# A change to a kernel

A Trainium2 kernel in Tile. Each change is traced through the code before it is run; then its result is given, and at the end why.

## The inputs

From the reference program:

~~~python
kernel_name = 'mk_adaln_ffn_d1_seqx_r4_cbbf86'
_drawn_inputs = setup_inputs
def setup_inputs(seed: int=0):
    np.random.seed(seed)
    _w = jnp.asarray
    def _rec_inputs():
        import jax
        import jax.numpy as jnp
        _rk = jax.random.key(seed)
        x = -7.109e-05 + 0.9999 * jax.random.normal(jax.random.fold_in(_rk, 1), (64, 64, 1024), jnp.float32)
        _lenS = 64 - jax.random.randint(jax.random.fold_in(_rk, 7), (64,), 0, max(1, 64 // 4) + 1, jnp.int32)
        _lenS2 = 64 - jax.random.randint(jax.random.fold_in(_rk, 8), (64,), 0, max(1, 64 // 4) + 1, jnp.int32)
        itok_B_0_15 = jax.random.randint(jax.random.fold_in(_rk, 11), (64,), 0, 16, jnp.int32)
        return (x, itok_B_0_15)
    x, itok_B_0_15 = _rec_inputs()
    def _L0_cond_setup():
        import jax, jax.numpy as jnp
        import numpy as np
        B, C, T = (64, 64, 1024)
        S, D = (16, 64)
        key = jax.random.key(seed)
        k1, k2, k3 = jax.random.split(key, 3)
        x = jax.random.normal(k1, (B, C, T), dtype=jnp.float32)
        condition = jax.random.randint(k2, (B,), 0, S, dtype=jnp.int64)
        bound = float(np.sqrt(6.0 / C))
        weights = jax.random.uniform(k3, (S, C, D), dtype=jnp.float32, minval=-bound, maxval=bound)
        return {'x': x, 'condition': condition, 'weights': weights}
    _L0_cond_all = _L0_cond_setup()
    _L0_cond_in = {k: v for k, v in _L0_cond_all.items() if k in ('weights',)}
    del _L0_cond_all
    def _L0_ffn_setup():
        import jax, jax.numpy as jnp
        import numpy as np
        NUM_EXPERTS = 4
        HIDDEN = 1024
        RANK = 8
        ALPHA = 8.0
        SCALE = ALPHA / RANK
        key = jax.random.key(seed)
        ks = jax.random.split(key, 6)
        B, T, H, E, R = (4, 1024, HIDDEN, NUM_EXPERTS, RANK)
        x = jax.random.normal(ks[0], (B, T, H), dtype=jnp.float32)
        W_up = jax.random.normal(ks[1], (H, H), dtype=jnp.float32) / np.sqrt(H)
        gate_w = jax.random.normal(ks[2], (E, H), dtype=jnp.float32) / np.sqrt(H)
        expert_bias = jnp.zeros((E,), dtype=jnp.float32)
        lora_A = jax.random.normal(ks[3], (E, R, H), dtype=jnp.float32) / np.sqrt(H)
        lora_B = jax.random.normal(ks[4], (E, H, R), dtype=jnp.float32) * 0.01
        return {'x': x, 'W_up': W_up, 'gate_w': gate_w, 'expert_bias': expert_bias, 'lora_A': lora_A, 'lora_B': lora_B}
    _L0_ffn_all = _L0_ffn_setup()
    _L0_ffn_in = {k: v for k, v in _L0_ffn_all.items() if k in ('W_up', 'gate_w', 'expert_bias', 'lora_A', 'lora_B')}
    del _L0_ffn_all
    return {'x': x, 'itok_B_0_15': itok_B_0_15, 'L0_cond_weights': _L0_cond_in['weights'], 'L0_ffn_W_up': _L0_ffn_in['W_up'], 'L0_ffn_gate_w': _L0_ffn_in['gate_w'], 'L0_ffn_expert_bias': _L0_ffn_in['expert_bias'], 'L0_ffn_lora_A': _L0_ffn_in['lora_A'], 'L0_ffn_lora_B': _L0_ffn_in['lora_B']}
def setup_inputs(seed=0):
    import zlib
    import numpy as np
    out = dict(_drawn_inputs(seed))
    spreads = {'L0_ffn_expert_bias': (0.0, 0.1)}
    factors = {}
    for name, (base, spread) in spreads.items():
        noise = np.random.default_rng([zlib.crc32(name.encode()), seed]).standard_normal(out[name].shape)
        drawn = base * np.exp(spread * noise) if base else spread * noise
        out[name] = jnp.asarray(drawn.astype(out[name].dtype))
    for name, factor in factors.items():
        out[name] = (out[name] * factor).astype(out[name].dtype)
    return out
~~~

## The kernel

This version passes the check below.

~~~python
from contextlib import ExitStack
import concourse.bass as bass
import concourse.tile as tile
from concourse import mybir
from concourse.masks import make_identity
from concourse._compat import with_exitstack
F32 = mybir.dt.float32
F32R = mybir.dt.float32r
BF16 = mybir.dt.bfloat16
I32 = mybir.dt.int32
ALU = mybir.AluOpType
AX = mybir.AxisListType
P = 128
KC = 8
KH = KC // 2
H = KC * P
E, R = 4, 8
ER = E * R
G = E + ER
NW = G + H
NB = NW // 2
CUT = 264
LEFT = 512 - CUT
COLS = ((0, 354), (354, 354), (708, 352))
WARM = 32
GATE = (("lg", E), ("mx", 1), ("sc", E), ("m2", 1), ("zm", ER))
HALVES = (slice(0, 64), slice(64, 128))
class InOrder:
    def __init__(self, tc, engine):
        self.tc, self.engine = tc, engine
    def __getattr__(self, name):
        fn = getattr(self.engine, name)
        return lambda *a, **k: self.tc.keep_in_program_order(fn(*a, **k))
@with_exitstack
def kernel_body(
    ctx: ExitStack,
    tc: tile.TileContext,
    x: bass.AP,
    xt: bass.AP,
    cond: bass.AP,
    cw: bass.AP,
    w: bass.AP,
    bias: bass.AP,
    lb: bass.AP,
    out: bass.AP,
):
    nc = tc.nc
    NP = x.shape[0]
    NG = NP // 2
    tensor, vector, scalar, pool = (
        InOrder(tc, e) for e in (nc.tensor, nc.vector, nc.scalar, nc.gpsimd)
    )
    cpool = ctx.enter_context(tc.tile_pool(name="const", bufs=1))
    xp = ctx.enter_context(tc.tile_pool(name="xhalf", bufs=6))
    ap = ctx.enter_context(tc.tile_pool(name="a", bufs=4))
    tp = ctx.enter_context(tc.tile_pool(name="t", bufs=10))
    up = ctx.enter_context(tc.tile_pool(name="u", bufs=2))
    yp = ctx.enter_context(tc.tile_pool(name="y", bufs=3))
    wsp = ctx.enter_context(tc.tile_pool(name="wsel", bufs=4))
    sp = ctx.enter_context(tc.tile_pool(name="small", bufs=2))
    psum = ctx.enter_context(tc.tile_pool(name="ps", bufs=1, space=bass.MemoryType.PSUM))
    BLOCKS = ("B11", "B21", "T1", "B22", "T2", "T3", "T4")
    wh = {b: cpool.tile([P, KH, NB], F32R, name=f"h{b}") for b in BLOCKS}
    wl = {b: cpool.tile([P, KH, NB], F32R, name=f"l{b}") for b in BLOCKS}
    raw, As, us, ys, wsel, zs, os_, ts = ({} for _ in range(8))
    def temp(name):
        return tp.tile([P, NB], F32, name=name, tag="t")
    def load_half(i, hf):
        t = raw[i, hf] = xp.tile([P, KH, P], F32, name="xh", tag="xh")
        nc.sync.dma_start(t, xt[i][:, KH * hf : KH * hf + KH])
    def sums(g, name):
        a, b = 2 * g, 2 * g + 1
        t = tp.tile([P, KH, P], F32, name=name, tag="t")
        f, one, two = {
            "S1": (pool.tensor_add, (b, 0), (b, 1)),
            "S2": (pool.tensor_sub, (g, "S1"), (a, 0)),
            "S3": (pool.tensor_sub, (a, 0), (b, 0)),
            "S4": (pool.tensor_sub, (a, 1), (g, "S2")),
        }[name]
        f(t, raw[one], raw[two])
        raw[g, name] = t
    def source(g, name):
        return {
            "A11": (2 * g, 0),
            "A12": (2 * g, 1),
            "A21": (2 * g + 1, 0),
            "A22": (2 * g + 1, 1),
        }.get(name, (g, name))
    def split_a(g, name, k=slice(0, KH)):
        if k.start == 0:
            As[g, name] = [ap.tile([P, KH, P], F32R, name=m, tag=m) for m in ("ah", "al")]
        h, lo = As[g, name]
        src = raw[source(g, name)]
        scalar.copy(h[:, k], src[:, k])
        vector.tensor_sub(lo[:, k], src[:, k], h[:, k].bitcast(F32))
    def load_b(q, k):
        t = raw[q, k] = temp("wraw")
        i, j = int(q[1]) - 1, int(q[2]) - 1
        nc.sync.dma_start(t, w[j][:, KH * i + k])
    def split_b(q, k):
        scalar.copy(wh[q][:, k], raw[q, k])
        vector.tensor_sub(wl[q][:, k], raw[q, k], wh[q][:, k].bitcast(F32))
    def sum_b(q, k, engine=pool):
        t = raw[q, k] = temp(q)
        f, one, two = {
            "T1": (engine.tensor_sub, "B12", "B11"),
            "T3": (engine.tensor_sub, "B22", "B12"),
            "T2": (engine.tensor_add, "T3", "B11"),
            "T4": (engine.tensor_sub, "B21", "T2"),
        }[q]
        f(t, raw[one, k], raw[two, k])
    def chain():
        return psum.tile([P, 1024], F32, name="c", tag="c", bufs=3)
    def product(c, g, a, b, first, hooks):
        h, lo = As[g, a]
        for k in range(KH):
            for o, n in ((c[:, LEFT:512], slice(0, CUT)), (c[:, 512 : LEFT + NB], slice(CUT, NB))):
                for m, (l, r) in enumerate(((h, wh[b]), (h, wl[b]), (lo, wh[b]))):
                    tensor.matmul(
                        o,
                        l[:, k],
                        r[:, k, n],
                        start=first and k == 0 and m == 0,
                        stop=k == KH - 1 and m == 2,
                        skip_group_check=True,
                    )
            for kk, fn, *args in hooks:
                if kk == k:
                    fn(*args)
    def body(c):
        return c[:, LEFT : LEFT + NB]
    def u_tiles(i):
        if i not in us:
            us[i] = [up.tile([P, NW], F32R, name=m, tag=m) for m in ("uh", "ul")]
        return us[i]
    def u_split(i, hf, src, engine):
        n = slice(NB * hf, NB * hf + NB)
        h, lo = u_tiles(i)
        scalar.copy(h[:, n], src)
        engine.tensor_sub(lo[:, n], src, h[:, n].bitcast(F32))
    def u_of(i, hf, c):
        u_split(i, hf, body(c), vector)
    def u_sum(i, hf, c, t):
        s = temp("usum")
        vector.tensor_add(s, body(c), t)
        u_split(i, hf, s, pool)
    def keep(key, c):
        t = ts[key] = temp("t")
        scalar.copy(t, body(c))
    def keep_sum(key, c, t):
        s = ts[key] = temp("t")
        vector.tensor_add(s, body(c), ts[t])
    def load_y(i):
        ys[i] = yp.tile([P, H], F32, name="y", tag="y")
        nc.sync.dma_start(ys[i], x[i])
    def load_cond(i):
        t = wsel[i] = wsp.tile([P, 64], F32, name="wsel")
        pool.indirect_dma_start(
            out=t,
            out_offset=None,
            in_=cw,
            in_offset=bass.IndirectOffsetOnAxis(ap=idx[:, i : i + 1], axis=0),
        )
    def split_cond(i):
        b, t = bd[i % len(bd)], wsel.pop(i)
        for p in HALVES:
            scalar.copy(b[p, 0, p], t[p])
            vector.tensor_sub(b[p, 1, p], t[p], b[p, 0, p].bitcast(F32))
    def place():
        return psum.tile([P, 512], F32, name="o", tag="o", bufs=2)
    def apply(i, j):
        c0, n = COLS[j]
        c = slice(c0, c0 + n)
        b = bd[i % len(bd)]
        uh, ul = us[i]
        o = os_[i, j] = place()
        for m, (l, r) in enumerate(((b[:, 0], uh), (b[:, 1], uh), (b[:, 0], ul))):
            tensor.matmul(
                o[:, :n], l, r[:, c], start=m == 0, stop=m == 2, skip_group_check=True
            )
    def ycols(j):
        c0, n = COLS[j]
        s = G if j == 0 else 0
        return slice(s, n), slice(c0 + s - G, c0 + n - G)
    def gate(i):
        q = os_[i, 0]
        t = {m: sp.tile([P, n], F32, name=m) for m, n in GATE}
        zs[i] = sp.tile([P, 3, ER], F32, name="z3")
        vector.tensor_add(t["lg"], q[:, :E], bias_sb)
        vector.reduce_max(t["mx"], t["lg"], AX.X)
        vector.scalar_tensor_tensor(t["sc"], t["lg"], t["mx"], rank, ALU.is_equal, ALU.mult)
        vector.reduce_max(t["m2"], t["sc"], AX.X)
        vector.scalar_tensor_tensor(
            t["zm"].rearrange("p (e r) -> p e r", e=E),
            t["sc"].unsqueeze(2).to_broadcast([P, E, R]),
            t["m2"],
            q[:, E:G].rearrange("p (e r) -> p e r", e=E),
            ALU.is_equal,
            ALU.mult,
        )
        vector.tensor_copy(zs[i], t["zm"].unsqueeze(1).to_broadcast([P, 3, ER]))
    def turn(i):
        zp = place()
        tensor.transpose(zp[: 3 * ER, :P], zs[i].rearrange("p a b -> p (a b)"), ident)
        zt = zs[i] = sp.tile([3 * ER, P], F32R, name="zt")
        scalar.copy(zt, zp[: 3 * ER, :P])
        p = slice(2 * ER, 3 * ER)
        vector.tensor_sub(zt[p], zp[p, :P], zt[p].bitcast(F32))
    def delta(i, j):
        s, d = ycols(j)
        tensor.matmul(
            os_[i, j][:, s], zs[i], b3[:, d], start=False, stop=True, skip_group_check=True
        )
    def evict(i, j):
        s, d = ycols(j)
        vector.tensor_add(ys[i][:, d], os_.pop((i, j))[:, s], ys[i][:, d])
    def finish(i, j):
        apply(i, j)
        delta(i, j)
        evict(i, j)
    def store(i):
        nc.sync.dma_start(out[i], ys.pop(i))
    warm = cpool.tile([P, P], BF16, name="warm")
    vector.memset(warm, 0.0)
    wps = place()
    for a in range(WARM):
        tensor.matmul(wps[:, :P], warm, warm, start=True, stop=True)
    for i in range(2):
        raw[i, 0] = xp.tile([P, KH, P], F32, name="xh", tag="xh")
    for k in range(KH):
        load_b("B11", k)
        for i in range(2):
            nc.sync.dma_start(raw[i, 0][:, k], xt[i][:, k])
        split_b("B11", k)
        split_a(0, "A11", slice(k, k + 1))
        split_a(0, "A21", slice(k, k + 1))
    cond_sb = cpool.tile([P, NP], I32, name="cond_sb")
    for hf, p in enumerate(HALVES):
        nc.sync.dma_start(cond_sb[p], cond[hf : hf + 1].to_broadcast([64, NP]))
    row = cpool.tile([P, 1], I32, name="row")
    for p in HALVES:
        pool.iota(row[p], pattern=[[0, 1]], base=0, channel_multiplier=1)
    rowf = cpool.tile([P, 1], F32, name="rowf")
    pool.tensor_copy(rowf, row)
    ident = cpool.tile([P, P], F32, name="ident")
    make_identity(nc, ident)
    bd = [cpool.tile([P, 2, P], F32R, name=f"bd{n}") for n in range(4)]
    for b in bd:
        pool.memset(b.bitcast(F32), 0.0)
    rank = cpool.tile([P, E], F32, name="rank")
    for e in range(E):
        pool.memset(rank[:, e : e + 1], float(E - e))
    bias_sb = cpool.tile([P, E], F32, name="bias_sb")
    pool.dma_start(bias_sb, bias.to_broadcast([P, E]))
    idx = cpool.tile([P, NP], I32, name="idx")
    pool.tensor_scalar(idx, cond_sb, 64.0, rowf, ALU.mult, ALU.add)
    for i in range(2):
        load_cond(i)
    for i in range(2):
        load_half(i, 1)
    for k in range(KH):
        load_b("B21", k)
    def first_t1(k):
        sum_b("T1", k, vector)
        split_b("T1", k)
        load_b("B22", k)
    def load_b3():
        b3f = yp.tile([3 * ER, H], F32, name="b3f", tag="y")
        for a in range(3):
            nc.sync.dma_start(b3f[ER * a : ER * a + ER], lb)
        scalar.copy(b3, b3f)
        p = slice(ER, 2 * ER)
        pool.tensor_sub(b3[p], b3f[p], b3[p].bitcast(F32))
    b3 = cpool.tile([3 * ER, H], F32R, name="b3")
    def load_more(k):
        for q in ("B22", "B12", "B11", "B21"):
            load_b(q, k)
    def more_b(k):
        sum_b("T3", k)
        sum_b("T2", k)
        sum_b("T4", k)
        for q in ("T2", "T3", "T4"):
            split_b(q, k)
    c1, c2 = chain(), chain()
    product(c1, 0, "A11", "B11", True, [(0, split_b, "B21", 0), (2, split_a, 0, "A12"), (3, split_b, "B21", 1)])
    keep("t1", c1)
    for k in range(KH):
        load_b("B12", k)
    product(c2, 0, "A21", "B11", True, [(0, split_b, "B21", 2), (1, split_b, "B21", 3), (2, split_a, 0, "A22"), (3, first_t1, 0)])
    keep("tq", c2)
    product(c1, 0, "A12", "B21", False, [(0, first_t1, 1), (2, first_t1, 2), (3, split_cond, 0)])
    u_of(0, 0, c1)
    for i in (3, 2):
        for hf in range(2):
            load_half(i, hf)
    product(c2, 0, "A22", "B21", False, [(0, first_t1, 3), (1, split_b, "B22", 0), (2, split_b, "B22", 1), (3, apply, 0, 0)])
    u_of(1, 0, c2)
    load_y(0)
    c3 = chain()
    product(c3, 0, "A11", "T1", True, [(0, gate, 0), (1, split_b, "B22", 2), (2, split_b, "B22", 3), (3, split_cond, 1)])
    load_b3()
    load_y(1)
    load_more(0)
    load_cond(2)
    product(c3, 0, "A12", "B22", False, [(0, turn, 0), (1, apply, 1, 0), (1, sums, 1, "S1"), (1, sums, 1, "S2"), (2, more_b, 0)])
    u_sum(0, 1, c3, ts["t1"])
    load_more(1)
    load_cond(3)
    c1 = chain()
    product(c1, 0, "A21", "T1", True, [(0, delta, 0, 0), (0, evict, 0, 0), (0, gate, 1), (1, more_b, 1)])
    load_more(2)
    product(c1, 0, "A22", "B22", False, [(0, turn, 1), (1, finish, 0, 1), (1, finish, 0, 2), (1, store, 0), (2, more_b, 2), (3, split_a, 1, "A11"), (3, delta, 1, 0), (3, evict, 1, 0)])
    u_sum(1, 1, c1, ts["tq"])
    load_more(3)
    def steps(g):
        a, b = 2 * g, 2 * g + 1
        last = g == NG - 1
        first = g == 1
        nxt = not last
        h = [[] for _ in range(7)]
        pa, pb = a - 2, a - 1
        def at(s, k, fn, *args):
            h[s].append((k, fn, *args))
        c = {}
        cp = chains.get(g - 1)
        if first:
            at(0, 0, more_b, 3)
            at(0, 1, split_a, g, "S2")
            at(0, 2, split_a, g, "S1")
            at(0, 3, finish, pb, 1)
            at(1, 0, finish, pb, 2)
            at(1, 0, store, pb)
            at(1, 2, sums, g, "S3")
            at(1, 2, sums, g, "S4")
        else:
            at(0, 0, split_a, g, "S1")
            at(0, 0, lambda: u_sum(pb, 0, cp["c2"], ts["t1"]))
            at(0, 1, turn, pa)
            at(0, 3, delta, pa, 0)
            at(1, 0, evict, pa, 0)
            at(1, 1, finish, pa, 1)
            at(1, 3, finish, pa, 2)
            at(1, 3, store, pa)
            at(2, 0, split_cond, pb)
            at(2, 1, apply, pb, 0)
            at(2, 2, gate, pb)
            at(3, 1, turn, pb)
            at(3, 3, delta, pb, 0)
            at(3, 3, evict, pb, 0)
            at(4, 1, finish, pb, 1)
            at(4, 2, finish, pb, 2)
            at(4, 2, store, pb)
        at(1, 0, lambda: keep("t1", c["c1"]))
        if not last:
            order = [("c1", "A11", "B11"), ("c2", "S2", "T2"), ("c3", "S1", "T1"), ("c1", "A12", "B21"), ("c2", "S3", "T3"), ("c3", "S4", "B22"), ("c2", "A22", "T4")]
            at(1, 1, split_a, g, "A12")
            at(2, 0, lambda: keep_sum("t6", c["c2"], "t1"))
            at(2, 1, split_a, g, "S3")
            at(3, 0, lambda: keep_sum("t5", c["c3"], "t1"))
            at(3, 1, split_a, g, "S4")
            at(4, 0, lambda: u_of(a, 0, c["c1"]))
            at(4, 1, split_a, g, "A22")
            at(5, 0, lambda: u_sum(b, 1, c["c2"], ts["t5"]))
            at(5, 0, split_cond, a)
            at(5, 2, apply, a, 0)
            at(6, 0, lambda: u_sum(a, 1, c["c3"], ts["t6"]))
            at(6, 1, gate, a)
            at(0, 3, load_half, b + 2, 0)
            at(0, 3, load_half, b + 2, 1)
            at(1, 3, load_half, a + 2, 0)
            at(1, 3, load_half, a + 2, 1)
            at(2, 1, load_cond, a + 2)
            at(2, 1, load_cond, b + 2)
            at(3, 1, sums, g + 1, "S1")
            at(3, 2, sums, g + 1, "S2")
            at(5, 1, split_a, g + 1, "A11")
            at(5, 3, sums, g + 1, "S3")
            at(6, 2, split_a, g + 1, "S2")
            at(6, 3, sums, g + 1, "S4")
        else:
            order = [("c1", "A11", "B11"), ("c2", "S2", "T2"), ("c1", "A12", "B21"), ("c2", "S3", "T3"), ("c3", "S1", "T1"), ("c2", "A22", "T4"), ("c3", "S4", "B22")]
            at(0, 1, split_a, g, "A12")
            at(1, 1, split_a, g, "S3")
            at(2, 0, lambda: keep_sum("t6", c["c2"], "t1"))
            at(3, 0, lambda: u_of(a, 0, c["c1"]))
            at(2, 2, split_a, g, "A22")
            at(3, 2, split_a, g, "S4")
            at(4, 0, lambda: keep_sum("t7", c["c2"], "t1"))
            at(4, 0, split_cond, a)
            at(4, 0, split_cond, b)
            at(4, 3, apply, a, 0)
            at(5, 0, lambda: u_sum(b, 1, c["c3"], ts["t7"]))
            at(5, 0, gate, a)
            at(5, 2, turn, a)
            at(5, 3, delta, a, 0)
            at(5, 3, evict, a, 0)
            at(6, 0, lambda: u_sum(b, 0, c["c2"], ts["t1"]))
            at(6, 3, apply, b, 0)
        at(3, 2, load_y, a)
        at(5, 2, load_y, b)
        if not last:
            pass
        chains[g] = c
        seen = set()
        for s, (n, l, r) in enumerate(order):
            if n not in seen:
                c[n] = chain()
            product(c[n], g, l, r, n not in seen, h[s])
            seen.add(n)
        if last:
            u_sum(a, 1, c["c3"], ts["t6"])
            gate(b)
            finish(a, 1)
            turn(b)
            delta(b, 0)
            evict(b, 0)
            finish(b, 1)
            finish(a, 2)
            store(a)
            finish(b, 2)
            store(b)
    chains = {}
    for g in range(1, NG):
        steps(g)
_OUTS = [((64, 64, 1024), 'float32')]
def kernel(**inputs):
    import numpy as _np
    import concourse.bacc as _bacc
    import concourse.tile as _tile
    from concourse import mybir as _mybir
    from concourse.bass_utils import run_bass_kernel_spmd as _run
    a = {n: _np.asarray(v) for n, v in inputs.items()}
    NP = 32
    x = a["x"].reshape(NP, P, KC * P)
    xt = x.reshape(NP, P, KC, P).transpose(0, 3, 2, 1)
    w = _np.concatenate(
        [a["L0_ffn_gate_w"], a["L0_ffn_lora_A"].reshape(ER, KC * P), a["L0_ffn_W_up"]]
    )
    w = w.T.reshape(KC, P, NW).transpose(1, 0, 2)
    arrays = {
        "x": x,
        "xt": xt,
        "cond": a["itok_B_0_15"].reshape(NP, 2).T,
        "cw": a["L0_cond_weights"].reshape(16 * 64, 64),
        **{f"w{j}": w[:, :, NB * j : NB * j + NB] for j in range(2)},
        "bias": a["L0_ffn_expert_bias"].reshape(1, E),
        "lb": a["L0_ffn_lora_B"].transpose(0, 2, 1).reshape(ER, KC * P),
    }
    arrays = {f"in_{n}_dram": _np.ascontiguousarray(v) for n, v in arrays.items()}
    nc = _bacc.Bacc("TRN2", target_bir_lowering=False, num_devices=1)
    args = {
        n: nc.dram_tensor(n, v.shape, _mybir.dt.from_np(v.dtype), kind="ExternalInput").ap()
        for n, v in arrays.items()
    }
    g = lambda n: args[f"in_{n}_dram"]
    y = nc.dram_tensor("out_0_dram", (NP, P, KC * P), F32, kind="ExternalOutput").ap()
    with _tile.TileContext(nc) as tc:
        kernel_body(
            tc, g("x"), g("xt"), g("cond"), g("cw"), [g("w0"), g("w1")], g("bias"), g("lb"), y
        )
    r = _run(nc, [arrays], core_ids=[0])
    return r.results[0]["out_0_dram"].reshape(64, 64, 1024)
~~~

## The check

Each version is built for the chip and then run in the instruction-level simulator with its race detector on. The run must end, and the outputs must be finite and agree with the reference within bounds. A version can fail by a data race, a semaphore race, a deadlock, NaN or inf, wrong values, a read of memory that it has not written, or a refusal by the build. The simulator fills memory that was never written with NaN and refuses most reads of bytes that still belong to an earlier tile. Tile gives a tile its slot at its first write; tiles of one tag take their slots in the order in which the code first writes them, while other ready work may be reordered; a deadlock over slots is found when the kernel is built.

## Change 1, to the kernel above

~~~diff
--- before.py
+++ after.py
@@ -72,10 +72,10 @@
         a, b = 2 * g, 2 * g + 1
         t = tp.tile([P, KH, P], F32, name=name, tag="t")
         f, one, two = {
-            "S1": (pool.tensor_add, (b, 0), (b, 1)),
-            "S2": (pool.tensor_sub, (g, "S1"), (a, 0)),
-            "S3": (pool.tensor_sub, (a, 0), (b, 0)),
-            "S4": (pool.tensor_sub, (a, 1), (g, "S2")),
+            "S1": (vector.tensor_add, (b, 0), (b, 1)),
+            "S2": (vector.tensor_sub, (g, "S1"), (a, 0)),
+            "S3": (vector.tensor_sub, (a, 0), (b, 0)),
+            "S4": (vector.tensor_sub, (a, 1), (g, "S2")),
         }[name]
         f(t, raw[one], raw[two])
         raw[g, name] = t
@@ -100,13 +100,13 @@
     def split_b(q, k):
         scalar.copy(wh[q][:, k], raw[q, k])
         vector.tensor_sub(wl[q][:, k], raw[q, k], wh[q][:, k].bitcast(F32))
-    def sum_b(q, k, engine=pool):
+    def sum_b(q, k):
         t = raw[q, k] = temp(q)
         f, one, two = {
-            "T1": (engine.tensor_sub, "B12", "B11"),
-            "T3": (engine.tensor_sub, "B22", "B12"),
-            "T2": (engine.tensor_add, "T3", "B11"),
-            "T4": (engine.tensor_sub, "B21", "T2"),
+            "T1": (vector.tensor_sub, "B12", "B11"),
+            "T3": (vector.tensor_sub, "B22", "B12"),
+            "T2": (vector.tensor_add, "T3", "B11"),
+            "T4": (vector.tensor_sub, "B21", "T2"),
         }[q]
         f(t, raw[one, k], raw[two, k])
     def chain():
@@ -133,17 +133,17 @@
         if i not in us:
             us[i] = [up.tile([P, NW], F32R, name=m, tag=m) for m in ("uh", "ul")]
         return us[i]
-    def u_split(i, hf, src, engine):
+    def u_split(i, hf, src):
         n = slice(NB * hf, NB * hf + NB)
         h, lo = u_tiles(i)
         scalar.copy(h[:, n], src)
-        engine.tensor_sub(lo[:, n], src, h[:, n].bitcast(F32))
+        vector.tensor_sub(lo[:, n], src, h[:, n].bitcast(F32))
     def u_of(i, hf, c):
-        u_split(i, hf, body(c), vector)
+        u_split(i, hf, body(c))
     def u_sum(i, hf, c, t):
         s = temp("usum")
         vector.tensor_add(s, body(c), t)
-        u_split(i, hf, s, pool)
+        u_split(i, hf, s)
     def keep(key, c):
         t = ts[key] = temp("t")
         scalar.copy(t, body(c))
@@ -166,7 +166,10 @@
         for p in HALVES:
             scalar.copy(b[p, 0, p], t[p])
             vector.tensor_sub(b[p, 1, p], t[p], b[p, 0, p].bitcast(F32))
+    wide = []
     def place():
+        if wide and wide.pop(0):
+            return chain()[:, :512]
         return psum.tile([P, 512], F32, name="o", tag="o", bufs=2)
     def apply(i, j):
         c0, n = COLS[j]
@@ -213,27 +216,37 @@
         )
     def evict(i, j):
         s, d = ycols(j)
-        vector.tensor_add(ys[i][:, d], os_.pop((i, j))[:, s], ys[i][:, d])
+        o = os_.pop((i, j))[:, s]
+        if i >= NP - 2:
+            vector.tensor_add(ys[i][:, d], o, ys[i][:, d])
+            return
+        if j == 0:
+            ys[i] = yp.tile([P, H], F32, name="y", tag="y")
+        scalar.copy(ys[i][:, d], o)
+        if j == 2:
+            pool.dma_start(ys[i], x[i], accum_op=ALU.add)
+            nc.sync.dma_start(out[i], ys.pop(i))
     def finish(i, j):
         apply(i, j)
         delta(i, j)
         evict(i, j)
-    def store(i):
-        nc.sync.dma_start(out[i], ys.pop(i))
     warm = cpool.tile([P, P], BF16, name="warm")
     vector.memset(warm, 0.0)
     wps = place()
     for a in range(WARM):
         tensor.matmul(wps[:, :P], warm, warm, start=True, stop=True)
-    for i in range(2):
-        raw[i, 0] = xp.tile([P, KH, P], F32, name="xh", tag="xh")
+    raw[0, 0] = xp.tile([P, KH, P], F32, name="xh", tag="xh")
     for k in range(KH):
         load_b("B11", k)
-        for i in range(2):
-            nc.sync.dma_start(raw[i, 0][:, k], xt[i][:, k])
+        nc.sync.dma_start(raw[0, 0][:, k], xt[0][:, k])
         split_b("B11", k)
         split_a(0, "A11", slice(k, k + 1))
-        split_a(0, "A21", slice(k, k + 1))
+    load_half(1, 0)
+    for k in range(KH):
+        load_b("B21", k)
+        if k == 0:
+            load_half(0, 1)
+    load_half(1, 1)
     cond_sb = cpool.tile([P, NP], I32, name="cond_sb")
     for hf, p in enumerate(HALVES):
         nc.sync.dma_start(cond_sb[p], cond[hf : hf + 1].to_broadcast([64, NP]))
@@ -254,174 +267,250 @@
     pool.dma_start(bias_sb, bias.to_broadcast([P, E]))
     idx = cpool.tile([P, NP], I32, name="idx")
     pool.tensor_scalar(idx, cond_sb, 64.0, rowf, ALU.mult, ALU.add)
-    for i in range(2):
+    for i in range(4):
         load_cond(i)
-    for i in range(2):
-        load_half(i, 1)
-    for k in range(KH):
-        load_b("B21", k)
-    def first_t1(k):
-        sum_b("T1", k, vector)
-        split_b("T1", k)
-        load_b("B22", k)
+    b3 = cpool.tile([3 * ER, H], F32R, name="b3")
     def load_b3():
         b3f = yp.tile([3 * ER, H], F32, name="b3f", tag="y")
         for a in range(3):
             nc.sync.dma_start(b3f[ER * a : ER * a + ER], lb)
-        scalar.copy(b3, b3f)
+        raw["b3"] = b3f
+    def split_b3():
+        scalar.copy(b3, raw["b3"])
         p = slice(ER, 2 * ER)
-        pool.tensor_sub(b3[p], b3f[p], b3[p].bitcast(F32))
-    b3 = cpool.tile([3 * ER, H], F32R, name="b3")
+        vector.tensor_sub(b3[p], raw["b3"][p], b3[p].bitcast(F32))
+    def make_t1(k):
+        sum_b("T1", k)
+        split_b("T1", k)
+        load_b("B22", k)
     def load_more(k):
         for q in ("B22", "B12", "B11", "B21"):
             load_b(q, k)
     def more_b(k):
         sum_b("T3", k)
         sum_b("T2", k)
+        split_b("T2", k)
+        split_b("T3", k)
         sum_b("T4", k)
-        for q in ("T2", "T3", "T4"):
-            split_b(q, k)
-    c1, c2 = chain(), chain()
-    product(c1, 0, "A11", "B11", True, [(0, split_b, "B21", 0), (2, split_a, 0, "A12"), (3, split_b, "B21", 1)])
-    keep("t1", c1)
-    for k in range(KH):
-        load_b("B12", k)
-    product(c2, 0, "A21", "B11", True, [(0, split_b, "B21", 2), (1, split_b, "B21", 3), (2, split_a, 0, "A22"), (3, first_t1, 0)])
-    keep("tq", c2)
-    product(c1, 0, "A12", "B21", False, [(0, first_t1, 1), (2, first_t1, 2), (3, split_cond, 0)])
-    u_of(0, 0, c1)
-    for i in (3, 2):
-        for hf in range(2):
-            load_half(i, hf)
-    product(c2, 0, "A22", "B21", False, [(0, first_t1, 3), (1, split_b, "B22", 0), (2, split_b, "B22", 1), (3, apply, 0, 0)])
-    u_of(1, 0, c2)
-    load_y(0)
-    c3 = chain()
-    product(c3, 0, "A11", "T1", True, [(0, gate, 0), (1, split_b, "B22", 2), (2, split_b, "B22", 3), (3, split_cond, 1)])
-    load_b3()
-    load_y(1)
-    load_more(0)
-    load_cond(2)
-    product(c3, 0, "A12", "B22", False, [(0, turn, 0), (1, apply, 1, 0), (1, sums, 1, "S1"), (1, sums, 1, "S2"), (2, more_b, 0)])
-    u_sum(0, 1, c3, ts["t1"])
-    load_more(1)
-    load_cond(3)
-    c1 = chain()
-    product(c1, 0, "A21", "T1", True, [(0, delta, 0, 0), (0, evict, 0, 0), (0, gate, 1), (1, more_b, 1)])
-    load_more(2)
-    product(c1, 0, "A22", "B22", False, [(0, turn, 1), (1, finish, 0, 1), (1, finish, 0, 2), (1, store, 0), (2, more_b, 2), (3, split_a, 1, "A11"), (3, delta, 1, 0), (3, evict, 1, 0)])
-    u_sum(1, 1, c1, ts["tq"])
-    load_more(3)
-    def steps(g):
+        split_b("T4", k)
+    def run(g, order, hooks, c):
+        for s, (n, l, r, first) in enumerate(order):
+            if first:
+                c[n] = chain()
+            for kk, fn, *args in hooks[s]:
+                if kk < 0:
+                    fn(*args)
+            product(c[n], g, l, r, first, hooks[s])
+    c = {}
+    def eight(g):
+        a, b = 2 * g, 2 * g + 1
+        h = [[] for _ in range(8)]
+        def at(s, k, fn, *args):
+            h[s].append((k, fn, *args))
+        at(1, -1, lambda: keep("t1", c["1"]))
+        at(2, -1, lambda: keep("tq", c["2"]))
+        at(3, -1, lambda: u_of(a, 0, c["1"]))
+        at(4, -1, lambda: u_of(b, 0, c["2"]))
+        at(6, -1, lambda: u_sum(a, 1, c["3"], ts["t1"]))
+        at(2, 3, split_cond, a)
+        at(3, 3, split_cond, b)
+        at(4, 2, apply, a, 0)
+        at(4, 2, gate, a)
+        at(5, 1, turn, a)
+        at(5, 3, delta, a, 0)
+        at(5, 3, evict, a, 0)
+        at(6, 0, apply, b, 0)
+        at(6, 0, gate, b)
+        at(6, 3, turn, b)
+        at(7, 1, delta, b, 0)
+        at(7, 1, evict, b, 0)
+        at(7, 2, finish, a, 1)
+        at(7, 3, finish, a, 2)
+        if g == 0:
+            at(0, 0, split_a, g, "A21")
+            at(0, 1, split_b, "B21", 0)
+            at(0, 1, split_b, "B21", 1)
+            at(0, 2, split_a, g, "A12")
+            at(0, 3, split_b, "B21", 2)
+            at(0, 3, split_b, "B21", 3)
+            for k in range(KH):
+                at(1, -1, load_b, "B12", k)
+            at(1, 0, split_a, g, "A22")
+            for k in range(3):
+                at(1, k + 1, make_t1, k)
+            at(2, 0, make_t1, 3)
+            at(2, 1, split_b, "B22", 0)
+            at(2, 2, split_b, "B22", 1)
+            for i in (2, 3):
+                at(2, 3, load_half, i, 0)
+            at(3, 0, split_b, "B22", 2)
+            at(3, 1, split_b, "B22", 3)
+            at(3, 2, load_b3)
+            at(3, 3, load_more, 0)
+            at(4, 0, split_b3)
+            for i in (2, 3):
+                at(4, 1, load_half, i, 1)
+            at(5, 2, more_b, 0)
+            at(5, 3, load_more, 1)
+            at(5, 3, split_a, g + 1, "A11")
+            at(6, 2, split_a, g + 1, "A21")
+            at(6, 2, more_b, 1)
+            at(6, 3, load_more, 2)
+            at(7, 0, split_a, g + 1, "A12")
+        else:
+            p = a - 1
+            at(0, -1, lambda: u_sum(p, 1, cs[g - 1]["1"], ts["tq"]))
+            at(0, 0, split_a, g, "A22")
+            at(0, 2, finish, p, 1)
+            at(0, 3, finish, p, 2)
+            at(0, 3, more_b, 2)
+            at(0, 3, load_more, 3)
+            at(2, 0, more_b, 3)
+            for i in (b + 2, a + 2):
+                at(2, 1, load_half, i, 0)
+                at(3, 1, load_half, i, 1)
+            at(4, 3, load_cond, a + 2)
+            at(4, 3, load_cond, b + 2)
+            at(5, 0, sums, g + 1, "S1")
+            at(5, 2, sums, g + 1, "S2")
+            at(5, 3, split_a, g + 1, "A11")
+            at(6, 1, split_a, g + 1, "S2")
+            at(6, 2, sums, g + 1, "S3")
+            at(7, 0, split_a, g + 1, "S1")
+            at(7, 3, sums, g + 1, "S4")
+        run(
+            g,
+            (
+                ("1", "A11", "B11", True),
+                ("2", "A21", "B11", True),
+                ("1", "A12", "B21", False),
+                ("2", "A22", "B21", False),
+                ("3", "A11", "T1", True),
+                ("3", "A12", "B22", False),
+                ("1", "A21", "T1", True),
+                ("1", "A22", "B22", False),
+            ),
+            h,
+            c,
+        )
+        cs[g] = dict(c)
+    def seven(g):
         a, b = 2 * g, 2 * g + 1
         last = g == NG - 1
-        first = g == 1
-        nxt = not last
         h = [[] for _ in range(7)]
         pa, pb = a - 2, a - 1
+        cp = cs[g - 1]
         def at(s, k, fn, *args):
             h[s].append((k, fn, *args))
-        c = {}
-        cp = chains.get(g - 1)
-        if first:
-            at(0, 0, more_b, 3)
-            at(0, 1, split_a, g, "S2")
-            at(0, 2, split_a, g, "S1")
-            at(0, 3, finish, pb, 1)
-            at(1, 0, finish, pb, 2)
-            at(1, 0, store, pb)
-            at(1, 2, sums, g, "S3")
-            at(1, 2, sums, g, "S4")
+        if g == 2:
+            at(0, -1, lambda: u_sum(pb, 1, cp["1"], ts["tq"]))
+            at(0, 2, finish, pb, 1)
+            at(0, 3, finish, pb, 2)
         else:
-            at(0, 0, split_a, g, "S1")
-            at(0, 0, lambda: u_sum(pb, 0, cp["c2"], ts["t1"]))
-            at(0, 1, turn, pa)
-            at(0, 3, delta, pa, 0)
-            at(1, 0, evict, pa, 0)
-            at(1, 1, finish, pa, 1)
-            at(1, 3, finish, pa, 2)
-            at(1, 3, store, pa)
-            at(2, 0, split_cond, pb)
-            at(2, 1, apply, pb, 0)
-            at(2, 2, gate, pb)
-            at(3, 1, turn, pb)
-            at(3, 3, delta, pb, 0)
-            at(3, 3, evict, pb, 0)
-            at(4, 1, finish, pb, 1)
-            at(4, 2, finish, pb, 2)
-            at(4, 2, store, pb)
-        at(1, 0, lambda: keep("t1", c["c1"]))
+            at(0, -1, lambda: u_sum(pb, 0, cp["2"], ts["t1"]))
+            at(0, 1, finish, pa, 1)
+            at(0, 3, finish, pa, 2)
+            at(1, 2, apply, pb, 0)
+            at(1, 2, gate, pb)
+            at(2, 2, turn, pb)
+            at(3, 2, delta, pb, 0)
+            at(3, 2, evict, pb, 0)
+            at(3, 3, finish, pb, 1)
+            at(4, 1, finish, pb, 2)
+        at(1, -1, lambda: keep("t1", c["1"]))
         if not last:
-            order = [("c1", "A11", "B11"), ("c2", "S2", "T2"), ("c3", "S1", "T1"), ("c1", "A12", "B21"), ("c2", "S3", "T3"), ("c3", "S4", "B22"), ("c2", "A22", "T4")]
-            at(1, 1, split_a, g, "A12")
-            at(2, 0, lambda: keep_sum("t6", c["c2"], "t1"))
+            order = (
+                ("1", "A11", "B11", True),
+                ("2", "S2", "T2", True),
+                ("3", "S1", "T1", True),
+                ("1", "A12", "B21", False),
+                ("2", "S3", "T3", False),
+                ("3", "S4", "B22", False),
+                ("2", "A22", "T4", False),
+            )
+            if g > 2:
+                at(0, 2, split_a, g, "S1")
+            at(1, 0, split_a, g, "A12")
+            at(2, 0, lambda: keep_sum("t6", c["2"], "t1"))
             at(2, 1, split_a, g, "S3")
-            at(3, 0, lambda: keep_sum("t5", c["c3"], "t1"))
+            at(2, 2, split_cond, a)
+            at(3, -1, lambda: keep_sum("t5", c["3"], "t1"))
+            at(3, 2, split_a, g, "S4")
+            at(4, -1, lambda: u_of(a, 0, c["1"]))
+            at(4, 2, split_a, g, "A22")
+            at(5, -1, lambda: u_sum(b, 1, c["2"], ts["t5"]))
+            at(5, 0, apply, a, 0)
+            at(5, 0, gate, a)
+            at(6, -1, lambda: u_sum(a, 1, c["3"], ts["t6"]))
+            at(6, 0, turn, a)
+            at(6, 2, delta, a, 0)
+            at(6, 2, evict, a, 0)
+            at(6, 3, split_cond, b)
+            for i in (b + 2, a + 2):
+                at(0, 0, load_half, i, 0)
+                at(1, 0, load_half, i, 1)
+            at(1, 3, load_cond, a + 2)
+            at(3, 1, load_cond, b + 2)
+            at(2, 3, sums, g + 1, "S1")
+            at(3, 3, sums, g + 1, "S2")
+            at(4, 3, sums, g + 1, "S3")
+            at(5, 2, split_a, g + 1, "A11")
+            at(6, 1, split_a, g + 1, "S2")
+            at(6, 3, sums, g + 1, "S4")
+            if g == NG - 2:
+                for i in (a + 2, b + 2):
+                    at(6, 0, load_y, i)
+        else:
+            order = (
+                ("1", "A11", "B11", True),
+                ("2", "S2", "T2", True),
+                ("1", "A12", "B21", False),
+                ("2", "S3", "T3", False),
+                ("3", "S1", "T1", True),
+                ("2", "A22", "T4", False),
+                ("3", "S4", "B22", False),
+            )
+            at(0, 2, split_a, g, "A12")
+            at(1, 0, split_a, g, "S3")
+            at(2, 0, lambda: keep_sum("t6", c["2"], "t1"))
+            at(2, 1, split_a, g, "S1")
+            at(2, 2, split_cond, a)
+            at(3, -1, lambda: u_of(a, 0, c["1"]))
+            at(3, 0, split_a, g, "A22")
             at(3, 1, split_a, g, "S4")
-            at(4, 0, lambda: u_of(a, 0, c["c1"]))
-            at(4, 1, split_a, g, "A22")
-            at(5, 0, lambda: u_sum(b, 1, c["c2"], ts["t5"]))
-            at(5, 0, split_cond, a)
-            at(5, 2, apply, a, 0)
-            at(6, 0, lambda: u_sum(a, 1, c["c3"], ts["t6"]))
-            at(6, 1, gate, a)
-            at(0, 3, load_half, b + 2, 0)
-            at(0, 3, load_half, b + 2, 1)
-            at(1, 3, load_half, a + 2, 0)
-            at(1, 3, load_half, a + 2, 1)
-            at(2, 1, load_cond, a + 2)
-            at(2, 1, load_cond, b + 2)
-            at(3, 1, sums, g + 1, "S1")
-            at(3, 2, sums, g + 1, "S2")
-            at(5, 1, split_a, g + 1, "A11")
-            at(5, 3, sums, g + 1, "S3")
-            at(6, 2, split_a, g + 1, "S2")
-            at(6, 3, sums, g + 1, "S4")
-        else:
-            order = [("c1", "A11", "B11"), ("c2", "S2", "T2"), ("c1", "A12", "B21"), ("c2", "S3", "T3"), ("c3", "S1", "T1"), ("c2", "A22", "T4"), ("c3", "S4", "B22")]
-            at(0, 1, split_a, g, "A12")
-            at(1, 1, split_a, g, "S3")
-            at(2, 0, lambda: keep_sum("t6", c["c2"], "t1"))
-            at(3, 0, lambda: u_of(a, 0, c["c1"]))
-            at(2, 2, split_a, g, "A22")
-            at(3, 2, split_a, g, "S4")
-            at(4, 0, lambda: keep_sum("t7", c["c2"], "t1"))
-            at(4, 0, split_cond, a)
-            at(4, 0, split_cond, b)
-            at(4, 3, apply, a, 0)
-            at(5, 0, lambda: u_sum(b, 1, c["c3"], ts["t7"]))
-            at(5, 0, gate, a)
-            at(5, 2, turn, a)
+            at(3, 1, split_cond, b)
+            at(4, -1, lambda: keep_sum("t7", c["2"], "t1"))
+            at(4, 2, apply, a, 0)
+            at(4, 2, gate, a)
+            at(5, -1, lambda: u_sum(b, 1, c["3"], ts["t7"]))
+            at(5, 1, turn, a)
             at(5, 3, delta, a, 0)
             at(5, 3, evict, a, 0)
-            at(6, 0, lambda: u_sum(b, 0, c["c2"], ts["t1"]))
+            at(6, -1, lambda: u_sum(b, 0, c["2"], ts["t1"]))
             at(6, 3, apply, b, 0)
-        at(3, 2, load_y, a)
-        at(5, 2, load_y, b)
-        if not last:
-            pass
-        chains[g] = c
-        seen = set()
-        for s, (n, l, r) in enumerate(order):
-            if n not in seen:
-                c[n] = chain()
-            product(c[n], g, l, r, n not in seen, h[s])
-            seen.add(n)
+        run(g, order, h, c)
+        cs[g] = dict(c)
         if last:
-            u_sum(a, 1, c["c3"], ts["t6"])
+            wide.extend((False, True, True, True, False))
+            s = temp("usum")
+            vector.tensor_add(s, body(c["3"]), ts["t6"])
+            n = slice(NB, NW)
+            scalar.copy(us[a][0][:, n], s)
             gate(b)
-            finish(a, 1)
+            vector.tensor_sub(us[a][1][:, n], s, us[a][0][:, n].bitcast(F32))
             turn(b)
-            delta(b, 0)
-            evict(b, 0)
-            finish(b, 1)
-            finish(a, 2)
-            store(a)
-            finish(b, 2)
-            store(b)
-    chains = {}
-    for g in range(1, NG):
-        steps(g)
+            for i, j in ((b, 1), (b, 2), (a, 1), (a, 2)):
+                apply(i, j)
+            for i, j in ((b, 0), (b, 1), (b, 2), (a, 1), (a, 2)):
+                delta(i, j)
+                evict(i, j)
+                if j == 2:
+                    nc.sync.dma_start(out[i], ys[i])
+    cs = {}
+    for g in range(2):
+        eight(g)
+    for g in range(2, NG):
+        seven(g)
 _OUTS = [((64, 64, 1024), 'float32')]
 def kernel(**inputs):
     import numpy as _np
~~~

### Trace

1. The diff in order.
- `sums`, `sum_b`, `u_split`: the engine moves from pool to vector; tiles of tags t, uh and ul.
- `place`: a `wide` list can return `chain()[:, :512]` (tag c, 2 banks) instead of tag o.
- `evict`: for i < 62 a scalar copy into a fresh y tile, then an accumulating pool DMA of `x[i]`, then the store. For 62 and 63 the old vector add stays.
- Prologue: A21, A12, A22 and B21 are loaded sooner; four `load_cond` calls; `split_b3` separated from `load_b3`.
- `more_b`: T2 and T3 are split before T4 is formed.
- `eight` for groups 0 and 1, `seven` from 2 to 31, `run` with hooks at k = -1, and a new tail.

2. Hook mechanics. `run` sets `c[n] = chain()` and then calls hooks with `kk < 0`; `product` matches only k 0 to 3, so -1 hooks run once. `c` is one shared dict. Could a late read get the wrong tile? `eight(1)` step 0 replaces `c["1"]`, but its hook reads `cs[g - 1]["1"]`, a copy taken by `dict(c)`. The tile is the old one. `ts["t1"]` and `ts["tq"]` are rewritten at steps 1 and 2, after the step 0 hooks used the old ones.

3. Algebra. In `eight`, "1" is A11·B11 + A12·B21; "3" is A11·T1 + A12·B22 plus t1, which gives A11·B12 + A12·B22; the second "1" plus tq is the matching lower block. In the last `seven`, t6 takes c2 after S2·T2, t7 after S3·T3, "3" is read at (5,-1) holding S1·T1 and again after S4·B22. These are the sums the old tail formed. Weights: B21 is split by (0,3) and used at step 2; T1 is complete at (2,0), used at 4; B22 by (3,1), used at 5; T2 to T4 get k=3 at `eight(1)` (2,0), used in `seven(2)`.

4. Tag t, 10 slots. Group 0: B11×4 and B21×4 make 8. B21 is released by the step 0 splits. t1 and B12×4 then leave 9 live, and T1_0 is the tenth. Does B22_0 wait on anything later? No: `sum_b("T1", 0)` and `split_b("T1", 0)` stand before `load_b("B22", 0)`. After k=0 there are 8 live, then 7, then 6. `load_more(0)` joins t1 and tq: 6, and `more_b` stays at 9 or below. In `eight(1)`, t1, tq, four raw and three sums also stay within 9. At its peak, (5,-1), a middle `seven` has t1, t5, t6, three next-group sums and one usum: 7. No cycle.

5. Tag xh, 6 slots. Tiles 0 and 1 use four, tiles (2,0) and (3,0) make six at (2,3); (2,1) and (3,1) come at (4,1), after A11, A21, A12 and A22 were split. In `seven(2)`, (4,1) and (5,1) remain; four new halves make 6. Vector now waits for those loads in `sums`, yet each load's slot was freed by earlier lines.

6. Tags ah and al, 4 slots. Group 0 fills four. A11(1) at (5,3) follows A11's last product, step 4; A21(1) at (6,2) follows A12's, step 5; A12(1) at (7,0) follows A21's, step 6; A22(1) at `eight(1)` (0,0) follows step 7. In `seven(2)`, A12 at (1,0) takes A22(1); S3 at (2,1) takes A11 or S2; S4 takes the other; A22 at (4,2) takes S1, done at step 2. In the last group, S1 at (2,1) takes A11, A22 at (3,0) takes S2, and S4 at (3,1) takes A12, done at step 2. All are split before use.

7. Tag u, 2 slots. us[2] is written at `eight(1)` (3,-1), after `finish(0, 2)`; us[3] at (4,-1), after `finish(1, 2)` at (0,3). A middle `seven` writes a at (4,-1) after pa finished at (0,3), and b at (5,-1) after pb finished at (4,1). In the last group a is at (3,-1) and b at (5,-1): still after.

8. wsel and bd, 4 each. Conditions 0 to 3 are preloaded; 4 and 5 reuse slots of 0 and 1, split in group 0. For i=5, `split_cond` at `seven(2)` (6,3) precedes `apply` in `seven(3)` (1,2). Indices reach 63 only, as the last group loads none.

9. New `evict`. Columns are 0–318, 318–672 and 672–1024, so y is wholly written before `pool.dma_start(ys[i], x[i], accum_op=ALU.add)`. Is that legal? The Trainium skill's DMA page ties accumulation to SWDGE on GpSimd, with equal dtypes no cast is needed. The same page warns that an accumulate must not overlap another access of the same bytes. Tile orders the scalar writes, the DMA's write and the store through the one tile `ys[i]`, and the slot's next writer after the store. Every i below 62 meets j = 0, 1, 2 in that order. DRAM `x` is only read.

10. Tag y, 3 slots. b3f is released by `split_b3` at (4,0), before the first delta at (5,3). Near the end, 62 and 63 are loaded at `seven(30)` (6,0), before y60 at (6,2). 57, 58 and 59 already have stores emitted. y61 at `seven(31)` (3,2) waits for store 60, emitted at (0,3). Three slots suffice.

11. PSUM tail. Calls to `place` after `extend` are: `turn(b)` False; apply (b,1), (b,2), (a,1) True; (a,2) False. Chains c1, c2 and c3 have last readers at (3,-1), (6,-1) and the tail's first `tensor_add`, all before the applies. Suspicion: (a,2) needs an o slot while os_[b,0] waits for a delta that is later on tensor. The other slot is zp's, freed by `scalar.copy(zt` and the `tensor_sub` in `turn(b)`. If slots rotated strictly this would lock, but the passing kernel already ran os_[0,0], zp, then os_[1,0] before `delta(0, 0)`, and the slot comes from a free pool. It closes.

12. Bits in a borrowed chain bank: `apply` starts with `start=m == 0`, which the Trainium skill's PSUM page says clears the bank's bits in the written quadrants; the delta then adds. Each group owns its bank. `[:, :512]` is the chain's first bank, and n ≤ 354 fits.

13. Engine legality. Vector `tensor_sub(lo, src, h)` has at most one PSUM input; `b3[p]` starts at partition 32 in all operands. zt for b is complete before its deltas; zt's two slots hold a and b. us[a]'s low part is written before apply (a,1). No pool tile grew.

14. Forecast: no fault follows on any schedule. The riskiest accesses are the accumulating DMA, ordered by tile `ys[i]` between the copies and the store, and the tail's (a,2) slot, closed by zp's release in `turn`. The version should pass.

Verdict before the run: it passes the check (chance of passing: 85 in 100).

### Result

The version passed the check. It also gave the right result on a Trainium2 chip.

## Why change 1 passed

A near version deadlocked:

~~~text
DeadlockException: Deadlock detected!
Tile c_5611 (needed by I-5612, InstMatmult from kernel.py::33) is waiting for a slot of tag 'c' (without tag= or offset=, a tile's tag is its name) of pool 'ps' (bufs=3); all of that tag's slots are held by c_5599, c_5603, c_5607.
If the tiles on a line above must be live at the same time, raise bufs= for their tag or give some of them another tag.
  line 546, in kernel: with _tile.TileContext(nc) as tc:
~~~

From that version to this one:

~~~diff
--- before.py
+++ after.py
@@ -169,5 +169,5 @@
     wide = []
     def place():
-        if wide:
+        if wide and wide.pop(0):
             return chain()[:, :512]
         return psum.tile([P, 512], F32, name="o", tag="o", bufs=2)
@@ -492,5 +492,5 @@
         cs[g] = dict(c)
         if last:
-            wide.append(True)
+            wide.extend((False, True, True, True, False))
             s = temp("usum")
             vector.tensor_add(s, body(c["3"]), ts["t6"])
~~~

The place most easily broken is the tail, where four applies run before any delta: `for i, j in ((b, 1), (b, 2), (a, 1), (a, 2)):` calls `apply`, and only the next loop calls `delta` and `evict`. Each applied tile stays live until its evict. The matmuls are kept in program order by `InOrder`, so no delta can pass a blocked apply.

Tag c has three slots. `wide.extend((False, True, True, True, False))`, consumed by `wide.pop(0)`, sends the transpose tile to o, (b, 1), (b, 2) and (a, 1) to c, and (a, 2) back to o. One o slot holds `os_[b, 0]`; the other is freed once `turn(b)` has read its transpose tile, so (a, 2) has a slot.

The near version's `wide.append(True)` with `if wide:` sends all five to c. Its message names three holders, `c_5599`, `c_5603` and `c_5607`, and a fourth tile, `c_5611`. The steps of four fit a tile and the three matmuls of `apply`, so these are likely (b, 1), (b, 2), (a, 1) and the waiting (a, 2). The slot it needs is freed by an evict behind a delta issued after it. The rule, a tile waits until a slot of its tag is free, comes from the message.

The trace in hindsight. The forecast was right. Step 11 decided it: (a, 2) takes the o slot freed by `turn(b)`. The loop counts are wrong elsewhere, because `NP = 32` makes NG 16 and the last pair 30 and 31.
- Step 1, "for i < 62", "62 and 63" and "`seven` from 2 to 31": i < 30, 30 and 31, and 2 to 15.
- Step 8, "Indices reach 63 only": 31.
- Step 9, "Every i below 62": below 30.
- Step 10, "62 and 63", "`seven(30)`", "y60", "57, 58 and 59", "y61", "`seven(31)`" and "store 60": 30 and 31, `seven(14)`, y28, 25 to 27, y29, `seven(15)` and store 28.

The order argued in step 10 holds with the corrected numbers. Step 1 is also wrong that A21 is loaded sooner: its pieces were loaded inside the B11 loop, and `load_half(1, 0)` now stands after that loop; only A12, A22 and B21 moved earlier. The run settles the free-slot question for tag o.

To carry over. When a reordered tail opens several PSUM groups before closing any, count the tiles of each tag live at the last opening matmul, and check that some slot is freed by an instruction that does not wait behind it.
